# A change to a kernel

A Trainium2 kernel in Tile. Each change is traced through the code before it is run; then its result is given, and at the end why.

## The inputs

From the reference program:

~~~python
kernel_name = 'mk_pixart_seq_d1_seqx_r2_67aa4b'
~~~

The reference program's inputs, by name, type and shape:

~~~text
x: float32 [16, 1024, 512]
ctx_1024: float32 [16, 64, 512]
cond_1024: float32 [16, 512]
L0_xcond_Wq: float32 [512, 512]
L0_xcond_bq: float32 [512]
L0_xcond_Wkv: float32 [512, 1024]
L0_xcond_bkv: float32 [1024]
L0_xcond_Wp: float32 [512, 512]
L0_xcond_bp: float32 [512]
L0_xcond_Wss_q: float32 [512, 1024]
L0_xcond_bss_q: float32 [1024]
L0_xcond_Wss_kv: float32 [512, 1024]
L0_xcond_bss_kv: float32 [1024]
~~~

## The kernel

This version passes the check below. Parts that the changes do not touch are left out, as marked.

~~~python
import math
from contextlib import ExitStack
import concourse.bass as bass
import concourse.tile as tile
from concourse import mybir
from concourse._compat import with_exitstack
from concourse.masks import make_identity
F32 = mybir.dt.float32
AF = mybir.ActivationFunctionType
ALU = mybir.AluOpType
AX = mybir.AxisListType
PSUM = bass.MemoryType.PSUM
P = 128
# ... lines 14 to 32 left out
):
# ... lines 34 to 40 left out
    TB = 512
    NT = TB // P
    BPB = LQ // TB
    NB = B * BPB
    NJ = TB // 32
# ... lines 46 to 48 left out
    const = ctx.enter_context(tc.tile_pool(name="const", bufs=1))
# ... lines 50 to 52 left out
    big = ctx.enter_context(tc.tile_pool(name="big", bufs=1))
# ... lines 54 to 58 left out
    small = ctx.enter_context(tc.tile_pool(name="small", bufs=3))
    ps_s = ctx.enter_context(tc.tile_pool(name="ps_s", bufs=2, space=PSUM))
# ... lines 61 to 63 left out
    ring = [0, 1, 2, 3]
    def bank(name, k=None):
        if k is None:
            k = ring.pop(0)
            ring.append(k)
        return ps_m.tile([P, TB], F32, tag=f"mm{k}", name=name)
    early = opool.tile([P, NC, TB], F32, tag="ot", name="early").rearrange("p c n -> p (c n)")
# ... lines 71 to 76 left out
    x_tiles, r_tiles = {}, {}
    def rows_of(a, i):
        b, s = divmod(i, BPB)
        return a[b, s * TB : (s + 1) * TB, :].rearrange("(t p) h -> p t h", p=P)
    GROUPS = {"A": 0, "B": 1}
    PER = B // len(GROUPS)
    def load_x(i):
# ... lines 84 to 95 left out
        x_tiles[i] = t
    def load_residual(i):
        tag = "r" if i < NB - 1 else "x"
        r = xpool.tile([P, NT, H], F32, tag=tag, name=f"r_{i}")
        nc.sync.dma_start(r, rows_of(x, i))
        r_tiles[i] = r
# ... lines 102 to 121 left out
        at = 0
# ... lines 123 to 131 left out
        at = j * H + m * half
# ... lines 133 to 147 left out
    def load_projection(again=False):
        src = w_p.rearrange("(c p) o -> p c o", p=P)
        if again:
            nc.sync.dma_start(w_p_sb[:, : NC // 2, :], src[:, : NC // 2, :])
        else:
            nc.sync.dma_start(w_p_sb, src)
# ... lines 154 to 164 left out
    pc = bank("pc", 0)
# ... lines 166 to 174 left out
    nc.vector.tensor_tensor(silu_t[:, :, :B], pcv, den, ALU.mult)
# ... lines 176 to 178 left out
    def biases():
        pb = bank("pb", 1)
# ... lines 181 to 186 left out
    def spare(name, half):
        if half == 0:
            spares[name] = ps_s.tile([P, 2, TB], F32, tag="s", name=name)
        return spares[name][:, half, :]
    def scale_shift_rows(name, h):
        if h == 0:
            pss_tiles[name] = [bank(f"ps{k}_kv", 2 + k) if name == "kv" else spare("ss_q", k) for k in range(2)]
# ... lines 194 to 208 left out
    def scale_shift(name, off, h, n=1):
# ... lines 210 to 219 left out
        for j in range(h, h + n):
            both_ = ss[name].rearrange("p (e j c) b -> p e j c b", e=2, j=2)[:, :, j]
            bias = bias_t[:, off : off + 2 * NC].rearrange("p (e j c) -> p e j c", e=2, j=2)
            nc.vector.tensor_tensor(
# ... lines 224 to 226 left out
                ALU.add,
# ... lines 228 to 232 left out
    def rstd_of(mv, n, apart):
        rstd = small.tile([P, 2, n], F32, tag="rstdq", name="rstdq")
# ... lines 235 to 239 left out
        if apart:
            nc.scalar.activation(w, half, AF.Square, scale=2.0)
            nc.scalar.activation(ve, var, AF.Identity, bias=eps_sb)
            nc.scalar.mul(minus, mean, -1.0)
            nc.gpsimd.tensor_tensor(w, ve, w, ALU.mult)
            nc.gpsimd.tensor_scalar(w, w, -1.0, 3.0, ALU.mult, ALU.add)
            nc.gpsimd.tensor_tensor(rstd[:, 0, :], w, half, ALU.mult)
            nc.gpsimd.tensor_tensor(rstd[:, 1, :], rstd[:, 0, :], minus, ALU.mult)
        else:
            tt = nc.vector.scalar_tensor_tensor
            tt(w, half, -4.0, half, ALU.mult, ALU.mult)
            tt(w, var, EPS, w, ALU.add, ALU.mult)
            tt(rstd[:, 0, :], w, 3.0, half, ALU.add, ALU.mult)
            tt(rstd[:, 1, :], rstd[:, 0, :], -1.0, mean, ALU.mult, ALU.mult)
        return rstd
    q_mv, q_rstd = {}, {}
    def q_stats(i, ts=range(NT)):
        if ts[0] == 0:
            q_mv[i] = small.tile([P, NT, 2], F32, tag="mvq", name=f"mvq_{i}")
        for t in ts:
            row_stats(q_mv[i][:, t, :], x_tiles[i][:, t, :])
    def q_stats_two(i, ts, last=False):
        if i not in q_mv:
            q_mv[i] = small.tile([P, NT, 2], F32, tag="mvq", name=f"mvq_{i}")
        mv = q_mv[i]
        for t in ts:
            x = x_tiles[i][:, t, :]
            junk = rpool.tile([P, HPC * TB], F32, tag="spread", name=f"squares_{i}_{t}")[:, :H]
            nc.scalar.activation(junk, x, AF.Identity, scale=1.0 / H, accum_out=mv[:, t, 0:1])
            nc.scalar.activation(
                junk, x, AF.Square, scale=-1.0, bias=mv[:, t, 0:1], accum_out=mv[:, t, 1:2]
            )
    def q_square_mean(i, ts):
        nc.gpsimd.tensor_scalar_mul(q_mv[i][:, ts[0] : ts[-1] + 1, 1], q_mv[i][:, ts[0] : ts[-1] + 1, 1], 1.0 / H)
    def q_scale(i):
        apart = i != "A"
        q_rstd[i] = rstd_of(q_mv.pop(i), NT, apart)
# ... lines 277 to 287 stand in the diff
            row, rstd = x_tiles[i][:, t, :], q_rstd[i]
            if i == "A" and t % 2 == 0:
                nc.vector.tensor_scalar(
                    row, row, rstd[:, 0, t : t + 1], rstd[:, 1, t : t + 1], ALU.mult, ALU.add
                )
            else:
                normalise(row, row, rstd, t)
    def residual(i, ts=range(NT)):
        for t in ts:
            nc.gpsimd.tensor_add(r_tiles[i][:, t, :], r_tiles[i][:, t, :], b_p_sb)
    k_tiles, v_tiles = {}, {}
    xt_tiles, qt_tiles, ht_tiles = {}, {}, {}
    def turn(i, ts):
        if ts[0] == 0:
            ht_tiles[i] = hpool.tile([P, 4, NC, NT, 32], F32, tag="ht", name=f"ht_{i}")
        for t in ts:
            nc.vector.transpose(
                ht_tiles[i][:, :, :, t, :].rearrange("p k c b -> p c k b"),
                x_tiles[i][:, t, :].rearrange("p (c k b) -> p c k b", c=NC, k=4),
            )
        if ts[-1] == NT - 1:
            x_tiles.pop(i)
    def features_tile(i):
        if i in GROUPS:
            pool, tag = (big, "big0") if i == "A" else (qpool, "vb")
            t = pool.tile([P, NC, TB], F32, tag=tag, name=f"xk_{i}", bufs=1)
        else:
            t = qpool.tile([P, 4, NC, NT * 32], F32, tag="xt", name=f"xt_{i}")
        xt_tiles[i] = t
        return t
    def move(i, two=False, ks=range(4)):
        if ks[0] == 0:
            features_tile(i)
        ht, xt = ht_tiles[i], xt_tiles[i]
        if ks[-1] == 3:
            ht_tiles.pop(i)
        for k in ks:
# ... lines 325 to 329 left out
    def turned_features(i, t):
        if t == 0:
            features_tile(i)
        if t < 2:
            spares[i, t] = ps_s.tile([P, 2, TB], F32, tag="s", name=f"pxk_{i}_{t}")
        turned[i, t] = spares[i, t % 2][:, t // 2, :]
        for c in range(NC):
            nc.tensor.transpose(
                turned[i, t][:, c * P : (c + 1) * P], x_tiles[i][:, t, c * P : (c + 1) * P], ident
            )
        if t == NT - 1:
            x_tiles.pop(i)
    turned = {}
    def modulated(i, k, n, eng):
        t = 2 * n if eng is nc.vector else 2 * n + 1
        for c in (2 * k, 2 * k + 1):
            for j in range(2):
# ... lines 347 to 352 left out
                if eng is nc.vector:
                    eng.tensor_scalar(dst, src, scale, shift, ALU.mult, ALU.add)
# ... lines 355 to 357 left out
    def turned_products():
        features_tile(0)
        pxt.extend(spare(f"pxt_{c // 2}", c % 2) for c in range(NC))
        for t in range(NT):
            for c in range(NC):
                nc.tensor.transpose(
                    pxt[c][:, t * P : (t + 1) * P], x_tiles[0][:, t, c * P : (c + 1) * P], ident
                )
        x_tiles.pop(0)
# ... lines 367 to 384 left out
    HO, HT, HC = H // 2, TB // 2, NC // 2
# ... lines 386 to 388 left out
    def column_sums(name, w, tile_, steps=range(4), eng=nc.gpsimd):
        t = wsums[name] = tile_
        for k in steps:
            a, b, op = (
                (column_half(w, 1, 0), column_half(w, 1, 1), ALU.add),
# ... lines 394 to 439 left out
    def seven(i, name, n, banks):
# ... lines 441 to 443 left out
        if new:
            qa[name, k] = bank(f"p{name}_{i}_{n}", banks[k])
# ... lines 446 to 464 left out
    def seed(i, name, banks):
        qa[name, 1] = bank(f"p{name}_{i}_2", banks[1])
        nc.scalar.copy(qa[name, 1], qa[name, 0])
    OUTS = {1: (0, 0, 0), 2: (1, 0, 0), 6: (0, 1, 0), 7: (1, 1, 1), 3: (0, 0, 1)}
    ADDS = {2: (1, 0, 0), 5: (0, 1, 1), 4: (1, 1, 0)}
    def query_product(i, n):
        seven(i, "q", n, (0, 1))
# ... lines 472 to 477 left out
        w, at = w_p_sb if v == 7 else w_q_sb, HO + k % 2 * P
        return w[:, k // 2, at : at + P]
    def weight_quarter_sums(v):
# ... lines 481 to 483 left out
        tt(s(0), w(1, 0), w(1, 1), ALU.add)
# ... lines 485 to 489 left out
    def feature_quarters(i, v, eng=nc.gpsimd):
        tt, x, t = eng.tensor_tensor, feature_quarter(i, v), t_quarters
        tt(t[:, 0:2], x[:, 1, 0:2, :], x[:, 0:2, 0, :], ALU.subtract)
        tt(t[:, 2], x[:, 1, 1, :], t[:, 0], ALU.subtract)
        tt(t[:, 3], x[:, 0, 1, :], t[:, 2], ALU.subtract)
    def quarter_products(i, v, first):
        x, t, k = feature_quarter(i, v), t_quarters, 1 if v == 7 else 0
        w = lambda m, c: weight_quarter(v, m, c)
        s = lambda k: weight_quarter_sum(v, k)
        if first:
            qa["q", k] = bank(f"pq_{i}_{v}", k)
            todo = (
                (0, w(0, 0), x[:, 0, 0, :]),
                (1, s(0), t[:, 0]),
                (2, s(2), t[:, 1]),
                (3, s(1), t[:, 2]),
            )
        else:
            todo = (
                (0, w(0, 1), x[:, 0, 1, :]),
                (1, s(3), x[:, 1, 1, :]),
                (2, w(1, 1), t[:, 3]),
            )
        for q, lhsT, rhs in todo:
            nc.tensor.matmul(
                qa["q", k][:, q * P : (q + 1) * P],
                lhsT=lhsT,
                rhs=rhs,
                start=first and q == 0,
                stop=True,
                skip_group_check=True,
            )
    def quarter_copies(i, v):
        a = qa["q", 1 if v == 7 else 0]
        nc.scalar.copy(t_quarters[:, 0:2], a[:, : 2 * P].rearrange("p (k n) -> p k n", k=2))
    def quarter_adds(i, v):
        a, t, tt = qa["q", 1 if v == 7 else 0], t_quarters, nc.vector.tensor_tensor
        both_ = a[:, P : 3 * P].rearrange("p (k n) -> p k n", k=2)
        tt(t[:, 2], a[:, 3 * P :], t[:, 0], ALU.add)
        tt(both_, both_, t[:, 2:3].to_broadcast([P, 2, P]), ALU.add)
        tt(a[:, 3 * P :], a[:, 2 * P : 3 * P], t[:, 1], ALU.add)
# ... lines 531 to 539 left out
    def query_out(i, n):
        k, m, h = OUTS[n]
        if n == 2:
            qt_tiles[i] = qpool.tile([P, NC, TB], F32, tag="qt", name=f"qt_{i}", bufs=1)
        for o in (2 * m, 2 * m + 1):
            src, dst = places(qt_tiles[i], "q", h, k, o)
            nc.scalar.activation(dst, src, AF.Identity, bias=bq_t[:, o : o + 1])
    def query_added(i, n):
        k, m, h = ADDS[n]
        for o in (2, 3):
            src, dst = places(qt_tiles[i], "q", h, k, o)
            nc.vector.tensor_tensor(dst, src, dst, ALU.add)
    K_all = {g: kvpool.tile([P, NC, TB], F32, tag=f"K{g}", name=f"K_{g}") for g in GROUPS}
    V_all = {g: kvpool.tile([P, PER, 2, P], F32, tag=f"V{g}", name=f"V_{g}") for g in GROUPS}
    for g, at in GROUPS.items():
# ... lines 555 to 563 left out
    def key_added(i, n):
# ... lines 565 to 567 left out
        nc.vector.tensor_tensor(dst, src, dst, ALU.add)
# ... lines 569 to 574 left out
    def value_out(i, n):
# ... lines 576 to 578 left out
        nc.vector.tensor_tensor(dst, src, b.unsqueeze(1).to_broadcast([P, 2, HO]), ALU.add)
    def value_added(i, n):
        k, m, h = ADDS[n]
        src, dst = value_places(i, m, h, k)
        nc.vector.tensor_tensor(dst, src, dst, ALU.add)
# ... lines 584 to 611 left out
    def paired(i):
        return i < NB - 2
    s_tiles, m_tiles = {}, {}
    s_banks = {}
    def score_products(i, z):
        kt, qt = k_tiles[i // BPB], qt_tiles[i]
        pss = [ps_s.tile([P, 2, TB], F32, tag="s", name=f"ps_{i}_{z}_{e}") for e in range(2)]
# ... lines 619 to 630 left out
        if i < NB - 1:
# ... lines 632 to 634 left out
        s_tiles[i, z] = pool.tile([P, HPC, TB], F32, tag=tag, name=f"s_{i}_{z}")
        s_banks[i, z] = pss
    def maximum(i, z, e):
        nc.vector.tensor_reduce(
            m_tiles[i][:, z, 2 * e : 2 * e + 2, :],
            s_banks[i, z][e].rearrange("p r (j a) -> p r j a", a=32),
            AX.X,
            ALU.max,
            apply_transpose=True,
        )
    def copied(i, z, e):
        nc.scalar.copy(s_tiles[i, z][:, 2 * e : 2 * e + 2, :], s_banks[i, z][e])
    def scores(i, z, crossed=False):
        score_products(i, z)
        maximum(i, z, 0)
        copied(i, z, 1 if crossed else 0)
        maximum(i, z, 1)
        copied(i, z, 0 if crossed else 1)
    def both(dst, src, op):
        nc.vector.tensor_reduce(dst, src.rearrange("p z r j -> p (r j) z"), AX.X, op)
    def spread(i, src, name, other=False):
# ... lines 656 to 658 left out
        else:
            t = rpool.tile([P, HPC * TB], F32, tag="spread", name=name)
# ... lines 661 to 663 left out
    def maxima(i):
        m = small.tile([P, HPC * NJ], F32, tag="m", name=f"m_{i}", bufs=2)
        both(m, m_tiles.pop(i), ALU.max)
        mb_tiles[i] = spread(i, m, f"mb_{i}", other=i == NB - 1)
    def subtract(i, eng=nc.gpsimd, zs=(0, 1)):
        for z in zs:
            eng.tensor_tensor(s_tiles[i, z], s_tiles[i, z], mb_tiles[i], ALU.subtract)
    def lowered(i, e):
        rs = slice(2 * e, 2 * e + 2)
        nc.vector.tensor_tensor(
            s_tiles[i, 1][:, rs, :], s_banks[i, 1][e], mb_tiles[i][:, rs, :], ALU.subtract
        )
    def subtract_half(i, z, e):
        rs = slice(2 * e, 2 * e + 2)
        s = s_tiles[i, z][:, rs, :]
        nc.gpsimd.tensor_tensor(s, s, mb_tiles[i][:, rs, :], ALU.subtract)
    l_tiles = {}
    raw_tiles = {}
    def weights(i, z):
        s = p = s_tiles[i, z]
        if z == 1 and paired(i):
            raw_tiles[i] = s
            p = s_tiles[i, z] = big.tile([P, HPC, TB], F32, tag="big3", name=f"p_{i}")
        nc.scalar.activation(p, s, AF.Exp, scale=SCALE)
# ... lines 688 to 691 left out
    def exchanged(i, k):
        s0, s1 = s_tiles[i, 0], s_tiles[i, 1]
        if k == 0:
            raw_tiles[i] = big.tile([P, HPC, TB], F32, tag="big3", name=f"p_{i}")
# ... lines 696 to 704 left out
    def again(i, g):
        at = 64 * g
        nc.scalar.activation(
            s_tiles[i, 0][at + 32 : at + 64], raw_tiles[i][at : at + 32], AF.Exp, scale=SCALE
        )
        if g == 1:
            raw_tiles.pop(i)
    def sums(i, z):
        if z == 0:
            l_tiles[i] = small.tile([P, 2, HPC, NJ], F32, tag="m2", name=f"l2_{i}", bufs=2)
        nc.vector.tensor_reduce(
            l_tiles[i][:, z],
            s_tiles[i, z].rearrange("p r (j a) -> p r j a", a=32),
            AX.X,
            ALU.add,
            apply_transpose=True,
        )
    vb_tiles = {}
    def inverse(i):
        v = small.tile([P, HPC * NJ], F32, tag="v", name=f"v_{i}")
        both(v, l_tiles.pop(i), ALU.add)
        nc.vector.reciprocal(v, v)
        vb_tiles[i] = spread(i, v, f"vb_{i}", other=i == NB - 1)
    def divide(i, eng=nc.gpsimd):
        vb = vb_tiles.pop(i)
        for z in range(2):
            eng.tensor_tensor(s_tiles[i, z], s_tiles[i, z], vb, ALU.mult)
    sum_tiles, lt_tiles, vt_rows = {}, {}, {}
    def total(i):
        if 0 < i < NB - 2:
            t = qpool.tile([P, HPC, TB], F32, tag="vb", name=f"sum_{i}", bufs=1)
        else:
            pool, tag = (xpool, "x") if i else (big, "big2")
            t = pool.tile([P, HPC, TB], F32, tag=tag, name=f"sum_{i}")
        nc.gpsimd.tensor_tensor(t, s_tiles[i, 0], s_tiles[i, 1], ALU.add)
        sum_tiles[i] = t
    def row_total(i):
        lt_tiles[i] = small.tile([P, HPC, NJ], F32, tag="lt", name=f"lt_{i}", bufs=1)
        nc.vector.tensor_reduce(
# ... lines 744 to 746 left out
            ALU.add,
            apply_transpose=True,
        )
    def halves_total(i):
        lt_tiles[i] = small.tile([P, HPC, NJ], F32, tag="lt", name=f"lt_{i}", bufs=1)
        both(lt_tiles[i].rearrange("p r j -> p (r j)"), l_tiles.pop(i), ALU.add)
# ... lines 753 to 770 left out
    def read_rows(i, rs=range(HPC)):
        if rs[0] == 0:
            vb_tiles[i] = qpool.tile([P, NC, TB], F32, tag="vb", name=f"vb_{i}", bufs=1)
        for r in rs:
            src = vt_rows[i][r // 2].rearrange("(c k j) a -> k c (j a)", c=NC, k=2)
            src = src[r % 2 : r % 2 + 1].to_broadcast([32, NC, TB])
# ... lines 777 to 779 left out
    def spread_rows(i, cs=range(NC)):
        n = len(cs)
        v = vt_rows[i][:, cs[0] : cs[-1] + 1, :].rearrange("p c j -> p (c j)")
        if cs[0] == 0:
            vb_tiles[i] = qpool.tile([P, NC, TB], F32, tag="vb", name=f"vb_{i}", bufs=1)
# ... lines 785 to 790 left out
    def divided(i, es=None):
        vb = vb_tiles[i]
        po = po_tiles[i]
        if es is None:
            es = range(len(po))
        if es[0] == 0:
            pool, tag = (big, "big2") if i == NB - 2 else (opool, "ot")
            ot_tiles[i] = pool.tile([P, NC, TB], F32, tag=tag, name=f"ot_{i}")
        ot = ot_tiles[i]
        if es[-1] == len(po) - 1:
            vb_tiles.pop(i)
            po_tiles.pop(i)
        for e in es:
            if len(po) == NC:
                nc.vector.tensor_tensor(ot[:, e, :], po[e], vb[:, e, :], ALU.mult)
            else:
                cs = slice(2 * e, 2 * e + 2)
                nc.vector.tensor_tensor(ot[:, cs, :], po[e], vb[:, cs, :], ALU.mult)
    po_tiles, ot_tiles = {}, {}
    def mix(i, apart=True, ks=(None,) * NC):
        vt = v_tiles[i // BPB]
        if apart:
            pairs = [ps_s.tile([P, 2, TB], F32, tag="s", name=f"po_{i}_{e}") for e in range(2)]
            po = [pairs[c // 2][:, c % 2, :] for c in range(NC)]
            po_tiles[i] = pairs
        else:
            po = [bank(f"po_{i}_{c}", ks[c]) for c in range(NC)]
            po_tiles[i] = po
        for z in range(2):
            p = s_tiles.pop((i, z))
            if paired(i):
                for r in range(HPC):
                    for g in range(2):
                        rows = slice(64 * g, 64 * g + 64)
                        nc.tensor.matmul(
                            po[2 * g + z][32 * r : 32 * r + 32, :],
                            lhsT=vt[rows, z, 32 * r : 32 * r + 32],
                            rhs=p[rows, r, :],
                            start=True,
                            stop=True,
                        )
                continue
            for r in range(HPC):
                for c in range(NC):
                    rows = slice(32 * c, 32 * c + 32)
                    nc.tensor.matmul(
                        po[c][32 * r : 32 * r + 32, :],
                        lhsT=vt[rows, z, 32 * r : 32 * r + 32],
                        rhs=p[rows, r, :],
                        start=(z == 0),
                        stop=(z == 1),
                    )
    def mixed(i, es=(0, 1)):
        if es[0] == 0:
            if i == NB - 2:
                ot = hpool.tile([P, 4, NC, NT, 32], F32, tag="ht", name=f"ot_{i}")
                ot_tiles[i] = ot.rearrange("p k c t b -> p k (c t b)")
            else:
                ot_tiles[i] = opool.tile([P, NC, TB], F32, tag="ot", name=f"ot_{i}")
        n = NC // len(po_tiles[i])
        for e in es:
            for c in range(2 * e, 2 * e + 2, n):
                dst = ot_tiles[i][:, c : c + n, :] if n > 1 else ot_tiles[i][:, c, :]
                nc.scalar.copy(dst, po_tiles[i][c // n])
    pp_tiles = {}
    def project(i, t, later=False):
        pp = bank(f"pp_{i}_{t}")
        for c in range(NC):
            nc.tensor.matmul(
                pp,
                lhsT=ot_tiles[i][:, c, t * P : (t + 1) * P],
                rhs=w_p_sb[:, c, :],
                start=(c == 0),
                stop=(c == NC - 1),
            )
        pp_tiles[i, t] = pp
        if not later:
            projected(i, t)
    def projected(i, t):
        r = r_tiles[i]
        nc.vector.tensor_add(r[:, t, :], pp_tiles.pop((i, t)), r[:, t, :])
        nc.sync.dma_start(rows_of(out, i)[:, t, :], r[:, t, :])
        if t == NT - 1:
            r_tiles.pop(i)
    wt = {}
    def half_weights(k, o):
        return w_p_sb[:, k * HC : (k + 1) * HC, o * HO : (o + 1) * HO]
    def weight_sums():
        tt = nc.gpsimd.tensor_tensor
        WT = wt[0] = wpool.tile([P, 4, HC, HO], F32, tag="WT", name="WT")
        tt(WT[:, 0], half_weights(0, 1), half_weights(1, 1), ALU.add)
        tt(WT[:, 1], WT[:, 0], half_weights(0, 0), ALU.subtract)
        tt(WT[:, 2], half_weights(0, 0), half_weights(0, 1), ALU.subtract)
        tt(WT[:, 3], half_weights(1, 0), WT[:, 1], ALU.subtract)
    b_first, b_second = b_p_sb[:, :HO], b_p_sb[:, HO:]
# ... lines 886 to 900 stand in the diff
        k = acc_bank(i, 1 if k == 2 else 7)
        acc[k] = bank(f"pp_{i}_{k}", k)
        b = b.unsqueeze(1).to_broadcast([P, 2, HO])
        nc.scalar.copy(acc[k].rearrange("p (t h) -> p t h", t=2), b)
# ... lines 905 to 912 stand in the diff
    def row_sum(i, k, eng=nc.gpsimd):
        tt = eng.tensor_tensor
        if k == 0:
            s1_tiles[i] = opool.tile([P, HC, HT], F32, tag="s1", name=f"s1_{i}")
            tt(s1_tiles[i], half_rows(i, 1, 0), half_rows(i, 0, 0), ALU.subtract)
        elif k == 1:
            tt(half_rows(i, 1, 0), half_rows(i, 1, 1), half_rows(i, 1, 0), ALU.subtract)
        elif k == 2:
            s2_tiles[i] = opool.tile([P, HC, HT], F32, tag="s2", name=f"s2_{i}")
            tt(s2_tiles[i], half_rows(i, 1, 1), s1_tiles[i], ALU.subtract)
        else:
            tt(half_rows(i, 0, 1), half_rows(i, 0, 1), s2_tiles[i], ALU.subtract)
    def row_sums(i, n):
        for k in (2 * n, 2 * n + 1):
            row_sum(i, k)
    def product(i, n):
        rows, cols = {
            1: (lambda: half_rows(i, 0, 0), lambda: half_weights(0, 0)),
            2: (lambda: half_rows(i, 0, 1), lambda: half_weights(1, 0)),
            3: (lambda: half_rows(i, 1, 1), lambda: wt[0][:, 3]),
            4: (lambda: half_rows(i, 0, 1), lambda: half_weights(1, 1)),
            5: (lambda: s1_tiles[i], lambda: wt[0][:, 0]),
            6: (lambda: s2_tiles[i], lambda: wt[0][:, 1]),
            7: (lambda: half_rows(i, 1, 0), lambda: wt[0][:, 2]),
# ... lines 937 to 943 stand in the diff
                if i == NB - 1 and n in (1, 6, 5, 3):
                    to = z_halves[t][:, :HO]
                else:
                    to = acc[k][:, t * HO : (t + 1) * HO]
                nc.tensor.matmul(
                    to,
                    lhsT=rows[:, c, t * P : (t + 1) * P],
                    rhs=cols[:, c, :],
                    start=n == 2 and (i, 2) not in seeded and t == 0 and c == 0,
                    stop=c == HC - 1,
                    skip_group_check=True,
                )
    first_sums = const.tile([P, 3, P], F32, name="first_sums")
    seventh_sums, inner_bias = [], {}
    zero = const.tile([P, 1], F32, name="zero")
    nc.vector.memset(zero, 0.0)
    def inner_weight(v, m, c):
        w = w_p_sb if v == 1 else wt[0][:, 2]
        return w[:, c, m * P : (m + 1) * P]
    def inner_sum(v, k):
        if k == 2:
            return inner_weight(v, 1, 0)
        k = (0, 1, None, 2)[k]
        if v == 1:
            return first_sums[:, k]
        return seventh_sums[0] if k == 2 else b_second[:, k * P : (k + 1) * P]
    def inner_weight_sums(v):
        w = lambda m, c: inner_weight(v, m, c)
        s = lambda k: inner_sum(v, k)
        tt = nc.gpsimd.tensor_tensor
        if v == 7:
            seventh_sums.append(const.tile([P, P], F32, tag="ident", name="seventh_sums"))
        tt(s(0), w(1, 0), w(1, 1), ALU.add)
        tt(s(1), s(0), w(0, 0), ALU.subtract)
# ... lines 978 to 987 left out
    def inner_biased(i, v):
        k = acc_bank(i, v)
        acc[k] = bank(f"pp_{i}_{k}", k)
        nc.scalar.copy(acc[k][:, :HO], inner_bias[v])
        nc.scalar.copy(acc[k][:, HO:], zero.to_broadcast([P, HO]))
# ... lines 993 to 996 left out
    def inner_quarters(i, v, eng=nc.gpsimd):
        if v == 1:
            t = opool.tile([P, 4, P], F32, tag="s2", name=f"first_{i}")
        else:
            t = rpool.tile([P, HPC * TB], F32, tag="spread", name=f"seventh_{i}")
# ... lines 1002 to 1007 left out
    def inner_products(i, v, first):
# ... lines 1009 to 1024 left out
        for q, rhs, lhsT in todo:
            nc.tensor.matmul(
                acc[acc_bank(i, v)][:, q * P : (q + 1) * P],
# ... lines 1028 to 1033 left out
    def inner_copies(i, v):
        a = acc[acc_bank(i, v)].rearrange("p (k e n) -> p k e n", k=2, e=2)
        nc.scalar.copy(inner_tiles[i, v][:, 0:2], a[:, :, 0, :])
    def inner_adds(i, v):
        a, t, tt = acc[acc_bank(i, v)], inner_tiles[i, v], nc.vector.tensor_tensor
        both_ = a[:, P : 3 * P].rearrange("p (k n) -> p k n", k=2)
        tt(t[:, 2], a[:, 3 * P :], t[:, 0], ALU.add)
        tt(both_, both_, t[:, 2:3].to_broadcast([P, 2, P]), ALU.add)
        tt(a[:, 3 * P :], a[:, P : 2 * P], t[:, 1], ALU.add)
    def added(i, n):
        m, o = {1: (0, 0), 2: (0, 0), 6: (0, 1), 7: (1, 1), 5: (1, 1), 4: (0, 1), 3: (1, 0)}[n]
        r = r_tiles[i][:, 2 * m : 2 * m + 2, o * HO : (o + 1) * HO]
        k = acc_bank(i, n)
        if i < NB - 1 or n not in (1, 6, 5, 3):
            a = acc[k].rearrange("p (t h) -> p t h", t=2)
        if i == NB - 1:
            for ts in ((0,), (1,)) if n in (1, 6, 5, 3) else ((0, 1),):
                src = z_halves[ts[0]][:, :HO].unsqueeze(1) if len(ts) == 1 else a
                ts = slice(ts[0], ts[-1] + 1)
                nc.vector.tensor_add(r[:, ts, :], src, r[:, ts, :])
                if n == 5 and ts.start == 0:
                    continue
                if n == 5:
                    ts = slice(0, 2)
                if n in (2, 3, 4, 5):
                    dst = rows_of(out, i)[:, 2 * m : 2 * m + 2, o * HO : (o + 1) * HO]
                    nc.sync.dma_start(dst[:, ts, :], r[:, ts, :])
            return
        nc.vector.tensor_add(r, a, r)
        if n in (3, 4):
            nc.sync.dma_start(
                rows_of(out, i)[:, 2 * m : 2 * m + 2, :], r_tiles[i][:, 2 * m : 2 * m + 2, :]
            )
    w_k_sums = big.tile([P, 4, HC, HO], F32, tag='big2', name='w_k_sums')
    warm = bank('warm', 1)
# ... lines 1069 to 1072 left out
    q_stats('A', (0,))
    q_stats('A', (1,))
    q_stats('A', (2,))
    load_scale_shift('kv', w_ss_kv, 1)
    q_stats('A', (3,))
    q_scale('A')
    load_context_weights(1, 0)
    hidden('A', (0,))
# ... lines 1081 to 1085 left out
    hidden('A', (2,))
    hidden('A', (1,))
    turned_features('A', 1)
    hidden('A', (3,))
# ... lines 1090 to 1118 left out
    q_stats(0, (0,))
# ... lines 1120 to 1122 left out
    q_stats(0, (1,))
    q_stats(0, (2,))
    scale_shift_rows('q', 0)
    q_stats(0, (3,))
# ... lines 1127 to 1129 left out
    hidden(0, (1,))
    hidden(0, (2,))
    hidden(0, (0,))
# ... lines 1133 to 1141 left out
    hidden(0, (3,))
    scale_shift('q', 0, 0, 2)
    context_product('A', 'k', 5)
    q_stats('B', (0,))
    q_stats('B', (1,))
    q_stats('B', (2,))
# ... lines 1148 to 1155 left out
    q_stats('B', (3,))
# ... lines 1157 to 1164 left out
    hidden('B', (0,))
    hidden('B', (1,))
    context_out('A', 'k', 3)
    turned_features('B', 0)
    hidden('B', (3,))
    feature_sums(0, nc.gpsimd, (0,))
    context_out('A', 'v', 2)
    hidden('B', (2,))
# ... lines 1173 to 1178 left out
    q_stats(1, (0,))
    q_stats(1, (1,))
    query_product(0, 1)
    q_stats(1, (2,))
# ... lines 1183 to 1187 left out
    q_stats(1, (3,))
# ... lines 1189 to 1194 left out
    hidden(1, (0,))
    modulated('B', 0, 1, nc.vector)
    hidden(1, (2,))
    turn(1, (0,))
    context_product('A', 'v', 5)
    hidden(1, (1,))
    turn(1, (1,))
    load_projection()
# ... lines 1203 to 1205 left out
    hidden(1, (3,))
    query_out(0, 2)
# ... lines 1208 to 1211 left out
    query_out(0, 6)
# ... lines 1213 to 1216 left out
    q_stats(2, (0,))
    q_stats(2, (1,))
    move(1, two=True, ks=(0,))
    q_stats(2, (2,))
    move(1, two=True, ks=(1,))
    query_out(0, 7)
    q_stats(2, (3,))
    move(1, two=True, ks=(2,))
    modulated('B', 1, 1, nc.vector)
    move(1, two=True, ks=(3,))
    q_scale(2)
    modulated('B', 1, 1, nc.scalar)
    query_added(0, 5)
    load_x(3)
    context_out('A', 'v', 5)
    hidden(2, (0,))
    query_product(0, 4)
    context_out('A', 'v', 4)
    hidden(2, (1,))
    query_product(0, 3)
    hidden(2, (2,))
# ... lines 1238 to 1240 left out
    query_out(0, 3)
    query_added(0, 4)
# ... lines 1243 to 1249 left out
    hidden(2, (3,))
# ... lines 1251 to 1256 left out
    maximum(0, 0, 1)
# ... lines 1258 to 1260 left out
    copied(0, 0, 1)
    turn(2, (3,))
    load_x(4)
    move(2, ks=(0,))
    maximum(0, 0, 0)
    copied(0, 0, 0)
    move(2, ks=(1,))
# ... lines 1268 to 1270 left out
    move(2, ks=(2,))
    context_product('B', 'k', 2)
    feature_sums('B', nc.gpsimd, (2,))
    move(2, ks=(3,))
    q_stats(3, (0,))
    q_stats(3, (1,))
    feature_sums(1, nc.gpsimd, (2,))
    q_stats(3, (2,))
    context_out('B', 'k', 2)
    score_products(0, 1)
    q_stats(3, (3,))
# ... lines 1282 to 1284 left out
    copied(0, 1, 0)
    maximum(0, 1, 1)
    maximum(0, 1, 0)
    query_product(1, 6)
    q_scale(3)
    query_out(1, 2)
    context_product('B', 'k', 6)
    feature_sums('B', nc.gpsimd, (3,))
    hidden(3, (0,))
    context_product('B', 'k', 7)
    context_out('B', 'k', 6)
    hidden(3, (1,))
    context_product('B', 'k', 5)
    maxima(0)
    copied(0, 1, 1)
    context_out('B', 'k', 7)
    q_stats(4, (0,))
    query_out(1, 6)
    context_out('B', 'k', 5)
    query_product(1, 7)
    subtract(0, zs=(0,))
    subtract(0, zs=(1,))
# ... lines 1307 to 1310 left out
    hidden(3, (2,))
    turn(3, (0,))
    turn(3, (1,))
    hidden(3, (3,))
    turn(3, (2,))
    weights(0, 0)
    nc.gpsimd.tensor_tensor(b_diff, b_second, b_first, ALU.subtract)
    query_out(1, 7)
    value_move('A', (1,))
    query_added(1, 5)
    weights(0, 1)
# ... lines 1322 to 1324 left out
    q_stats(4, (1,))
    total(0)
    q_stats(4, (2,))
    scale_features(2, (1,))
    q_stats(4, (3,))
    context_out('B', 'k', 4)
    query_product(1, 3)
    move(3, ks=(0,))
    query_out(1, 3)
    scale_features(2, (2,))
    query_product(1, 4)
    query_added(1, 4)
    move(3, ks=(1,))
# ... lines 1338 to 1347 left out
    move(3, ks=(2,))
    maximum(1, 0, 0)
    copied(1, 0, 1)
    copied(1, 0, 0)
    maximum(1, 0, 1)
    context_product('B', 'v', 6)
    again(0, 0)
    move(3, ks=(3,))
    context_product('B', 'v', 7)
    hidden(4, (2,))
# ... lines 1358 to 1361 left out
    maximum(1, 1, 1)
    maximum(1, 1, 0)
# ... lines 1364 to 1366 left out
    again(0, 1)
    feature_sums(2, nc.gpsimd, (1,))
    context_product('B', 'v', 5)
    maxima(1)
    copied(1, 1, 1)
    context_out('B', 'v', 5)
    copied(1, 1, 0)
# ... lines 1374 to 1376 left out
    hidden(4, (0,))
    scale_features(3, (1,))
    mix(0)
    load_residual(0)
    feature_sums(2, nc.gpsimd, (3,))
    subtract(1, zs=(0,))
    q_stats(5, (0,))
    subtract(1, zs=(1,))
    value_move('B', (3,))
    q_stats(5, (1,))
    query_product(2, 2)
    q_stats(5, (2,))
# ... lines 1389 to 1392 left out
    load_residual(1)
    query_out(2, 2)
# ... lines 1395 to 1397 left out
    hidden(4, (1,))
    scale_features(3, (2,))
    weights(1, 0)
    query_product(2, 7)
    spread_rows(0)
    divided(0)
    query_out(2, 6)
# ... lines 1405 to 1407 left out
    query_out(2, 7)
    query_product(2, 4)
    query_added(2, 5)
# ... lines 1411 to 1414 left out
    weights(1, 1)
    total(1)
    swapped(1)
    biased(0, 2)
    query_added(2, 4)
    feature_sums(3, nc.gpsimd, (1,))
    query_out(2, 3)
    q_stats(5, (3,))
    hidden(4, (3,))
    q_scale(5)
    turn(4, (2,))
    product(0, 1)
    added(0, 1)
    score_products(2, 0)
    copied(2, 0, 0)
    feature_sums(3, nc.gpsimd, (2,))
    maximum(2, 0, 1)
    copied(2, 0, 1)
    hidden(5, (2,))
    product(0, 2)
    query_product(3, 1)
    query_seed(3)
    maximum(2, 0, 0)
# ... lines 1438 to 1442 left out
    added(0, 2)
    query_product(3, 2)
    move(4, ks=(0,))
    again(1, 0)
    inverse_rows(1)
    weight_sums()
    move(4, ks=(1,))
    move(4, ks=(2,))
    biased(0, 3)
    maximum(2, 1, 1)
    maximum(2, 1, 0)
    maxima(2)
    product(0, 7)
    move(4, ks=(3,))
    row_sums(0, 1)
    product(0, 6)
    again(1, 1)
    hidden(5, (0,))
    subtract(2, zs=(0,))
    added(0, 7)
    product(0, 4)
    hidden(5, (1,))
    added(0, 6)
    q_stats(6, (0,))
    query_out(3, 2)
    query_out(3, 6)
    product(0, 5)
    q_stats(6, (1,))
    q_stats(6, (2,))
    q_stats(6, (3,))
    added(0, 5)
    feature_sums(3, nc.gpsimd, (3,))
    spread_rows(1)
    copied(2, 1, 1)
    copied(2, 1, 0)
    mix(1)
    product(0, 3)
    added(0, 4)
    subtract(2, zs=(1,))
    weights(2, 0)
    added(0, 3)
    divided(1)
# ... lines 1485 to 1488 left out
    hidden(5, (3,))
    query_product(3, 7)
    query_out(3, 7)
    query_product(3, 5)
    query_added(3, 5)
    weights(2, 1)
    query_product(3, 4)
    biased(1, 2)
    product(1, 1)
# ... lines 1498 to 1500 left out
    added(1, 1)
# ... lines 1502 to 1504 left out
    product(1, 2)
    total(2)
    feature_quarters(4, 1)
    query_product(3, 3)
    query_added(3, 4)
    swapped(2)
    added(1, 2)
    feature_sums(4, nc.gpsimd, (0,))
    biased(1, 3)
    row_total(2)
    move(5, ks=(0,))
    row_sums(1, 1)
    query_out(3, 3)
    feature_sums(4, nc.gpsimd, (1,))
    q_scale(6)
    feature_sums(4, nc.gpsimd, (2,))
    weight_quarter_sums(7)
    move(5, ks=(1,))
    product(1, 7)
    move(5, ks=(2,))
    inverse_rows(2)
    feature_sums(4, nc.gpsimd, (3,))
    move(5, ks=(3,))
    load_residual(2)
    for i in range(3, NB - 2):
        a, b, n, f = (i - 1, i - 2, i + 1, i + 2)
        score_products(i, 0)
        maximum(i, 0, 0)
        quarter_products(n, 1, True)
        product(b, 6)
        copied(i, 0, 1)
        maximum(i, 0, 1)
        quarter_copies(n, 1)
        copied(i, 0, 0)
        score_products(i, 1)
        quarter_adds(n, 1)
        quarter_products(n, 1, False)
        added(b, 6)
        feature_quarters(n, 7)
        again(a, 0)
        query_seed(n)
        again(a, 1)
# ... lines 1547 to 1554 stand in the diff
        copied(i, 1, 1)
        added(b, 7)
        quarter_products(n, 7, True)
# ... lines 1558 to 1564 stand in the diff
        added(b, 5)
        product(b, 4)
        product(b, 3)
        quarter_adds(n, 7)
        quarter_products(n, 7, False)
        spread_rows(a)
        added(b, 4)
# ... lines 1572 to 1588 stand in the diff
        if i < NB - 3:
            turn(i + 3, (0,))
        biased(a, 2)
        if i < NB - 3:
            turn(i + 3, (1,))
        product(a, 1)
        weights(i, 0)
        query_product(n, 4)
        weights(i, 1)
        output_seed(a)
        if i < NB - 3:
            turn(i + 3, (2,))
        product(a, 2)
        if i < NB - 3:
            turn(i + 3, (3,))
        row_sum(a, 1)
        query_added(n, 5)
        total(i)
        if i + 3 < NB and i < NB - 5:
            load_x(i + 5)
        swapped(i)
        query_product(n, 3)
        if i + 3 < NB:
            move(i + 3, ks=(0,))
        if i + 3 < NB:
            move(i + 3, ks=(1,))
        row_sum(a, 2)
        if i + 4 < NB:
            q_stats(i + 4, (2,))
        scale_features(f, (2,))
        if i + 3 < NB:
            move(i + 3, ks=(2,))
        if i + 4 < NB:
            q_stats(i + 4, (3,))
# ... lines 1623 to 1636 stand in the diff
        row_total(i)
        inverse_rows(i)
        if i + 3 < NB:
            move(i + 3, ks=(3,))
        load_residual(i)
        row_sum(a, 3)
        feature_sums(f, nc.gpsimd, (2,))
        feature_sums(f, nc.gpsimd, (3,))
# ... lines 1645 to 1769 stand in the diff
    added(z, 4)
    added(z, 3)
_INS = [
    "x",
    "ctx_1024",
    "cond_1024",
    "L0_xcond_Wq",
    "L0_xcond_bq",
    "L0_xcond_Wkv",
    "L0_xcond_bkv",
    "L0_xcond_Wp",
    "L0_xcond_bp",
    "L0_xcond_Wss_q",
    "L0_xcond_bss_q",
    "L0_xcond_Wss_kv",
    "L0_xcond_bss_kv",
]
_OUTS = [((16, 1024, 512), "float32")]
def kernel(**inputs):
    import numpy as _np
    import concourse.bacc as _bacc
    import concourse.tile as _tile
    from concourse import mybir as _mybir
    from concourse.bass_utils import run_bass_kernel_spmd as _run
    nc = _bacc.Bacc("TRN2", target_bir_lowering=False, num_devices=1)
    arrays, args = {}, []
    for name in _INS:
        a = _np.ascontiguousarray(inputs[name])
        arrays[f"in_{name}_dram"] = a
        args.append(nc.dram_tensor(f"in_{name}_dram", a.shape, _mybir.dt.from_np(a.dtype), kind="ExternalInput").ap())
    for i, (shape, dtype) in enumerate(_OUTS):
        dt = _mybir.dt.from_np(_np.dtype(dtype))
        args.append(nc.dram_tensor(f"out_{i}_dram", shape, dt, kind="ExternalOutput").ap())
    with _tile.TileContext(nc) as tc:
# ... lines 1804 to 1806 left out
~~~

## The check

Each version is built for the chip and then run in the instruction-level simulator with its race detector on. The run must end, and the outputs must be finite and agree with the reference within bounds. A version can fail by a data race, a semaphore race, a deadlock, NaN or inf, wrong values, a read of memory that it has not written, or a refusal by the build. The simulator fills memory that was never written with NaN and refuses most reads of bytes that still belong to an earlier tile. Tile gives a tile its slot at its first write; tiles of one tag take their slots in the order in which the code first writes them, while other ready work may be reordered; a deadlock over slots is found when the kernel is built. The race detector takes semaphore waits and drains, with what follows from them, as order. Queue order serves between TensorE's matmuls and transposes, except in the row-tile case below; on another engine it does not order a compute instruction's write after an earlier compute instruction's read, whatever the distance. It also counts as data races, when nothing orders them, two engines on one PSUM bank and 32-partition quadrant, reads included; two matmuls from different row tiles of one tiling mode into one bank and quadrant; and two Pool instructions in which different Q7 cores both read or both write the same 16 partitions, the cores being counted from each operand's start partition. A wait on an engine's compute instruction covers its earlier compute instructions. Most reads of SBUF or PSUM bytes last written under another tensor's name are refused, padding included.

## Change 1, to the kernel above

~~~diff
--- before.py
+++ after.py
@@ -277,11 +277,6 @@
     def normalise(dst, src, rstd, j):
         nc.scalar.activation(
             dst, src, AF.Identity, bias=rstd[:, 1, j : j + 1], scale=rstd[:, 0, j : j + 1]
-        )
-    def hidden_apart(i, t):
-        row, rstd = x_tiles[i][:, t, :], q_rstd[i]
-        nc.gpsimd.tensor_scalar(
-            row, row, rstd[:, 0, t : t + 1], rstd[:, 1, t : t + 1], ALU.mult, ALU.add
         )
     def hidden(i, ts):
         for t in ts:
@@ -886,15 +881,17 @@
     b_diff = const.tile([P, HO], F32, name="b_diff")
     acc = {}
     def acc_bank(i, n):
-        if n == 2 and i >= NB - 2:
-            return 1 if i == NB - 2 else 3
-        return (2 if n in (1, 6, 5, 3) else 3) - (2 if i == NB - 1 else 0)
+        if i == NB - 1 and n == 2:
+            return 4
+        return (2 if n in (1, 6, 5, 3) else 3) - (2 if i in (NB - 3, NB - 1) else 0)
     z_halves = []
     def biased(i, k):
         b = b_first if k == 2 else b_diff
         if i == NB - 1 and k == 2:
+            pair = ps_s.tile([P, 2, TB], F32, tag="s", name=f"pp_{i}_0b")
             z_halves.append(bank(f"pp_{i}_0", 0))
-            z_halves.append(ps_s.tile([P, 2, TB], F32, tag="s", name=f"pp_{i}_0b")[:, 0, :])
+            z_halves.append(pair[:, 0, :])
+            acc[4] = pair[:, 1, :]
             for h in z_halves:
                 nc.scalar.copy(h[:, :HO], b)
             return
@@ -905,8 +902,9 @@
     seeded = set()
     def output_seed(i):
         seeded.add((i, 2))
-        acc[3] = bank(f"pp_{i}_2", 3)
-        nc.scalar.copy(acc[3], acc[2])
+        k = acc_bank(i, 2)
+        acc[k] = bank(f"pp_{i}_2", k)
+        nc.scalar.copy(acc[k], acc[acc_bank(i, 1)])
     s1_tiles, s2_tiles = {}, {}
     def half_rows(i, m, k):
         return ot_tiles[i][:, k * HC : (k + 1) * HC, m * HT : (m + 1) * HT]
@@ -937,7 +935,7 @@
         }[n]
         rows, cols = rows(), cols()
         k = acc_bank(i, n)
-        if n == 2 and (i, 2) not in seeded:
+        if n == 2 and (i, 2) not in seeded and k < 4:
             acc[k] = bank(f"pp_{i}_{n}", k)
         for t in range(2):
             for c in range(HC):
@@ -1547,8 +1545,8 @@
         product(b, 5)
         maximum(i, 1, 1)
         maximum(i, 1, 0)
+        copied(i, 1, 0)
         maxima(i)
-        lowered(i, 0)
         query_product(n, 2)
         query_out(n, 2)
         query_product(n, 6)
@@ -1558,7 +1556,7 @@
         query_out(n, 6)
         subtract(i, zs=(0,))
         if i + 4 < NB:
-            q_stats_two(i + 4, (0,))
+            q_stats(i + 4, (0,))
         if i + 4 < NB:
             q_stats(i + 4, (1,))
         quarter_copies(n, 7)
@@ -1572,17 +1570,17 @@
         if i < NB - 3:
             hidden(i + 3, (3,))
         if i < NB - 3:
-            hidden_apart(i + 3, 1)
+            hidden(i + 3, (1,))
         added(b, 3)
         mix(a)
         if i < NB - 3:
-            hidden_apart(i + 3, 0)
+            hidden(i + 3, (0,))
         query_product(n, 5)
         if i < NB - 3:
             hidden(i + 3, (2,))
         divided(a, (0,))
         query_out(n, 7)
-        subtract_half(i, 1, 1)
+        subtract(i, zs=(1,))
         divided(a, (1,))
         row_sum(a, 0)
         scale_features(f, (3,))
@@ -1623,14 +1621,12 @@
         scale_features(f, (0,))
         added(a, 2)
         scale_features(f, (1,))
-        if f < NB - 1:
+        if f < NB:
             feature_quarters(f, 1)
         biased(a, 3)
         query_added(n, 4)
         feature_sums(f, nc.gpsimd, (0,))
         query_out(n, 3)
-        if i + 4 < NB:
-            q_square_mean(i + 4, range(1))
         if i + 4 < NB:
             q_scale(i + 4)
         feature_sums(f, nc.gpsimd, (1,))
@@ -1645,125 +1641,144 @@
         product(a, 7)
         if i == NB - 3:
             load_residual(NB - 1)
-    y, z = (NB - 2, NB - 1)
-    ring[:] = [1, 0]
-    load_projection(again=True)
+    y, z = NB - 2, NB - 1
     score_products(y, 0)
     maximum(y, 0, 0)
+    quarter_products(z, 1, True)
+    product(y - 2, 6)
+    copied(y, 0, 1)
     maximum(y, 0, 1)
-    product(y - 2, 6)
+    quarter_copies(z, 1)
     copied(y, 0, 0)
-    query_product(z, 1)
-    copied(y, 0, 1)
     score_products(y, 1)
+    quarter_adds(z, 1)
+    quarter_products(z, 1, False)
+    added(y - 2, 6)
+    feature_quarters(z, 7)
     query_seed(z)
+    product(y - 2, 5)
+    maximum(y, 1, 1)
+    maximum(y, 1, 0)
+    again(y - 1, 0)
+    again(y - 1, 1)
+    maxima(y)
+    lowered(y, 0)
+    lowered(y, 1)
     query_product(z, 2)
-    added(y - 2, 6)
-    maximum(y, 1, 0)
-    maximum(y, 1, 1)
+    query_out(z, 2)
     query_product(z, 6)
-    maxima(y)
+    added(y - 2, 7)
+    quarter_products(z, 7, True)
+    query_out(z, 6)
     subtract(y, zs=(0,))
-    again(y - 1, 0)
-    query_out(z, 2)
-    query_product(z, 7)
-    query_out(z, 6)
+    quarter_copies(z, 7)
+    added(y - 2, 5)
+    product(y - 2, 4)
+    product(y - 2, 3)
+    quarter_adds(z, 7)
+    quarter_products(z, 7, False)
+    added(y - 2, 4)
+    added(y - 2, 3)
     query_product(z, 5)
     query_out(z, 7)
+    weights(y, 0)
     query_product(z, 4)
+    weights(y, 1)
     query_added(z, 5)
+    total(y)
     query_product(z, 3)
-    product(y - 2, 5)
-    again(y - 1, 1)
     query_added(z, 4)
-    added(y - 2, 7)
-    copied(y, 1, 0)
+    query_out(z, 3)
     spread_rows(y - 1)
-    copied(y, 1, 1)
-    subtract(y, zs=(1,))
-    query_out(z, 3)
+    mix(y - 1)
+    divided(y - 1, (0,))
+    divided(y - 1, (1,))
+    row_sum(y - 1, 0)
+    biased(y - 1, 2)
     score_products(z, 0)
-    weights(y, 0)
-    added(y - 2, 5)
-    product(y - 2, 3)
+    product(y - 1, 1)
     maximum(z, 0, 0)
     copied(z, 0, 1)
-    weights(y, 1)
-    total(y)
-    product(y - 2, 4)
-    residual(y - 1)
     copied(z, 0, 0)
     maximum(z, 0, 1)
-    added(y - 2, 3)
-    added(y - 2, 4)
-    mix(y - 1, apart=False, ks=(2, 3, 1, 0))
-    divided(y - 1)
+    output_seed(y - 1)
     score_products(z, 1)
     maximum(z, 1, 0)
     maximum(z, 1, 1)
+    copied(z, 1, 1)
+    maxima(z)
+    copied(z, 1, 0)
+    product(y - 1, 2)
+    row_sum(y - 1, 1)
+    row_sum(y - 1, 2)
     row_total(y)
-    copied(z, 1, 1)
     inverse_rows(y)
-    maxima(z)
-    biased(y, 2)
-    copied(z, 1, 0)
-    project(y - 1, 0)
+    load_residual(y)
     subtract(z, zs=(0,))
-    project(y - 1, 1)
-    load_residual(y)
-    biased(y, 3)
+    subtract(z, zs=(1,))
+    added(y - 1, 2)
+    biased(y - 1, 3)
+    row_sum(y - 1, 3)
+    product(y - 1, 6)
+    product(y - 1, 7)
+    weights(z, 0)
+    added(y - 1, 6)
+    sums(z, 0)
+    product(y - 1, 5)
     mix(y)
     spread_rows(y)
-    divided(y)
-    project(y - 1, 2, later=True)
-    weights(z, 0)
-    projected(y - 1, 2)
-    sums(z, 0)
-    project(y - 1, 3, later=True)
-    product(y, 1)
-    added(y, 1)
-    subtract(z, zs=(1,))
+    divided(y, (0,))
+    divided(y, (1,))
+    added(y - 1, 7)
+    added(y - 1, 5)
+    row_sum(y, 0)
     weights(z, 1)
     sums(z, 1)
-    row_sum(y, 0)
     halves_total(z)
     inverse_rows(z)
-    product(y, 2)
+    biased(y, 2)
+    product(y - 1, 4)
+    product(y, 1)
+    product(y - 1, 3)
+    added(y - 1, 4)
+    added(y - 1, 3)
+    output_seed(y)
+    row_sum(y, 1)
     row_sum(y, 2)
-    row_sum(y, 1)
-    product(y, 6)
-    product(y, 7)
-    row_sum(y, 3)
-    added(y, 6)
-    product(y, 5)
-    added(y, 7)
-    added(y, 5)
-    added(y, 2)
-    biased(z, 3)
-    projected(y - 1, 3)
     spread_rows(z, (0, 1))
     spread_rows(z, (2, 3))
     mix(z)
     divided(z, (0,))
     divided(z, (1,))
+    product(y, 2)
+    product(y, 6)
+    added(y, 2)
+    biased(y, 3)
+    row_sum(y, 3)
+    added(y, 6)
+    product(y, 5)
+    product(y, 7)
+    added(y, 5)
     biased(z, 2)
-    product(y, 3)
-    product(y, 4)
-    added(y, 4)
+    biased(z, 3)
     product(z, 1)
     row_sum(z, 0, nc.vector)
+    added(y, 7)
+    product(y, 4)
     product(z, 2)
     row_sum(z, 2, nc.vector)
     added(z, 1)
+    product(y, 3)
+    added(y, 4)
     product(z, 6)
     row_sum(z, 1)
+    added(y, 3)
     product(z, 7)
     added(z, 6)
     row_sum(z, 3)
     added(z, 7)
     product(z, 5)
     added(z, 2)
-    added(y, 3)
     product(z, 4)
     added(z, 5)
     product(z, 3)
~~~

### Trace

1. The hunks in order.
 - `hidden_apart` is removed.
 - `acc_bank`: block 29 (NB-3) now gets banks 0/1, block 30 gets 2/3, block 31 gets 0/1, and its product 2 gets key 4.
 - `biased`: the ps_s `pair` keeps half 0 in `z_halves` and half 1 as `acc[4]`.
 - `output_seed`: banks come from `acc_bank`.
 - `product`: no `bank()` call for k = 4.
 - Loop: `copied(i,1,0)` replaces `lowered(i,0)`; `q_stats` replaces `q_stats_two` and `q_square_mean`; `hidden` replaces `hidden_apart`; `subtract(i, zs=(1,))` replaces `subtract_half`; `feature_quarters` now also runs for f = 31.
 - Tail: rewritten. Block 29 uses the seven products, not `project`. The second `load_projection`, `residual(y-1)` and the ring reset are gone.

2. Sizes: B = 16, BPB = 2, NB = 32, NC = 4, y = 30, z = 31, HO = HT = 256, HC = 2.

3. Statistics. `q_stats_two` left a sum of squares in `mv[:, 0, 1]`, and `q_square_mean(…, range(1))` scaled it by 1/H. Both go, and tile 0 now takes `row_stats` like tiles 1 to 3. `q_stats(i+4,(0,))` satisfies `ts[0] == 0` and allocates `mvq` before tile 1 writes. `hidden` sends rows 0 and 1 to `normalise`, the same scale and bias on ScalarE. These hunks agree.

4. Is any half of `s_tiles[i,1]` lowered twice or never? In the loop `copied(i,1,0)` and `copied(i,1,1)` fill both halves, and one `subtract(i, zs=(1,))` covers both. In the tail `lowered(y,0)` and `lowered(y,1)` write both halves from PSUM already subtracted, after `maxima(y)`, and only `subtract(y, zs=(0,))` follows. For z both halves are copied and `subtract` runs for 0 and 1. Each half is lowered exactly once.

5. Query of z by quarters. `feature_quarters(f,1)` at i = 29 gives f = 31 and sits before `feature_sums(f, …, (0,))`, as for every other f. The tail then runs quarter products 1, copies, second products, adds, `feature_quarters(z,7)`, seed, 2, 6, quarters 7, 5, 4, 3. That is the loop's order. `weight_quarter_sum` for v = 7 reads `w_p_sb[:, k // 2, HO + …]`, the block of `half_weights(0, 1)`. Would the removed reload be missed? Only `project` reads that block as projection weights; `product` uses (0,0), (1,0), (1,1) and `wt[0]`. No `project` call is left in the tail, and with no reload the query weights stay there for z. The body of `feature_quarter` is left out.

6. Block 29 in banks 0/1. `biased(y-1,2)` takes bank 0 after `query_out(z,3)`, the last reader of the query accumulators. Product 1 adds to bank 0. `output_seed` takes k = `acc_bank(29,2)` = 1 and copies `acc[0]`. Product 2 adds there, `added(…,2)` reads `acc[1]`, then `biased(…,3)` makes a new bank 1 tile. Product 6 goes to bank 0 and is added before product 5; product 7 goes to bank 1 and is added before product 4; product 3 follows `added(…,5)`. The sums are P1+P2; P1+P6 plus P7+P4; P7 plus P1+P6+P5; and P1+P6+P5+P3. The bias is b_first, plus b_diff for the second column half. So the dropped `residual(y-1)` leaves no bias missing.

7. Are the written bits set where ScalarE seeded? The Trainium skill's PSUM page says a matmul without `first_mm` adds only where the bit is set, and ScalarE writes change none. Banks 0/1 last held query products. `quarter_products` starts once at q = 0 and then writes four 128-column blocks over 128 partitions, so all 512 columns are set; the later products go on without any printed clear (`seven`'s flags are left out). Banks 2/3 carry block 28's full products into block 30. Bank 0 for `z_halves[0]` and bank 1 for `biased(z,3)` follow block 29. `pair[:, 0, :]` lies in a ps_s bank that mix filled across all columns and four quadrants.

8. `acc[4]`. The pair is [128, 2, 512] fp32, 4096 bytes per partition, so half 1 is one whole 2 KiB bank. Product 2 of z is not seeded, so `start` holds at t = 0, c = 0 and clears that bank alone. t0,c1 adds; t1,c0 finds clear bits and overwrites; t1,c1 adds. All 512 columns are written before `added(z,2)` reads `acc[4]` rearranged to [P, 2, 256]. The start cannot clear half 0, which is a different bank. Bias for (0,0) arrives through `added(z,1)`. ScalarE on half 0 and TensorE on half 1 are on different banks.

9. Blocks 30 and 31. y: bias, 1, seed to bank 3, 2, 6, `added` 2, bias 3, `added` 6, 5, 7, `added` 5, `added` 7, 4, 3. Each add precedes the next accumulation in its bank. The output DMA at n = 4 follows adds 2 and 6; the one at n = 3 follows 7 and 5. z: `added` 1 before product 6, 6 before 5, 7 before 4, 5 before 3. The DMA at n = 2 follows add 1, and at n = 5 follows add 7. `row_sum(·,3)` comes after product 2 in all three blocks, `row_sum(·,1)` after `row_sum(·,0)`.

10. Can slots form a cycle? ps_s tiles go: scores y0, y1, mix(29), scores z0, z1, mix(30), mix(31), pair. Each group's readers (maximum, copied or lowered, divided) are issued before the next group needs both slots; `maxima(y)` rests on the maxima alone, so `lowered` is not blocked. vb, with one buffer, goes 29, 30, 31, each divided before the next spread. s1 of y follows product(29,5), s2 of y follows product(29,6); the same holds for z against y. ot of z follows product(29,3). r of 30 can take r of 28, whose last add was issued earlier. `lt` of y is consumed by `inverse_rows(y)` before `halves_total(z)`. The pool and tag for z's score tiles are left out; `copied(z,1,1)` now precedes `row_total(y)`, but that reduction depends only on y's weights.

11. `mix(y-1)` now uses ps_s pairs. `po[2*g+z]` receives only row tile g, so no bank sees two row tiles, and `divided` takes the two-pair branch with halves 0 and 1.

12. Forecast: no fault follows from the printed lines. The riskiest new access is the seeded accumulation of block 29 in banks 0/1, closed by quarter products that set every column's bit; next is `acc[4]`, closed by the pair spanning two whole banks. What is left is doubt about omitted helper bodies.

Verdict before the run: it passes the check (chance of passing: 83 in 100).

### Result

The version passed the check.

## Why change 1 passed

A near version deadlocked:

~~~text
DeadlockException: Deadlock detected!
Tile s_30_1_8829 (needed by I-8852, InstTensorTensor from kernel.py::668) is waiting for a slot of tag 'big1' of pool 'big' (bufs=1); all of that tag's slots are held by s_29_1_8609.
If the tiles on a line above must be live at the same time, raise bufs= for their tag or give some of them another tag.
  line 1818, in kernel: with _tile.TileContext(nc) as tc:
~~~

From that version to this one:

~~~diff
--- before.py
+++ after.py
@@ -1660,4 +1660,6 @@
     maximum(y, 1, 1)
     maximum(y, 1, 0)
+    again(y - 1, 0)
+    again(y - 1, 1)
     maxima(y)
     lowered(y, 0)
@@ -1688,6 +1690,4 @@
     query_added(z, 4)
     query_out(z, 3)
-    again(y - 1, 0)
-    again(y - 1, 1)
     spread_rows(y - 1)
     mix(y - 1)
~~~

The weakest place is the slot that `lowered(y, 0)` needs. It is the first write of s_30_1, and the message puts that tile in tag 'big1' of pool 'big' with bufs=1, held by s_29_1. For block 29, `weights` runs `raw_tiles[i] = s` and puts the exponentials in a new 'big3' tile. s_29_1 therefore stays alive until `again(y - 1, 1)`, the last printed reader of `raw_tiles`, which it pops.

This version issues `again(y - 1, 0)` and `again(y - 1, 1)` before `maxima(y)` and `lowered(y, 0)`, so the holder's readers stand ahead of the claimant.

The near version differs only in placing both calls after `query_out(z, 3)`. Its message shows an InstTensorTensor waiting for that slot. Likely cycle, since the message names only the waiter and the holder: `again` then stood on ScalarE behind `weights(y, 1)`, which reads s_30_1, and behind query outputs whose inputs need VectorE work issued after `lowered`.

The bufs=1 limit comes from the message, and the lifetime from the code.

The seeded sums and `acc[4]` hold as traced.

On a chip. No chip run of this version is shown, and a pass in the simulator leaves that open.

The trace in hindsight. The pass was forecast, but no step examined the place where the near version broke. Step 10 decided on slots.

Step 10 is false in "`maxima(y)` rests on the maxima alone, so `lowered` is not blocked": `lowered` also needs the slot of s_29_1, held until `again(y - 1, 1)`.

Step 5 is false in "copies, second products, adds": the tail runs `quarter_copies(z, 1)`, `quarter_adds(z, 1)`, then `quarter_products(z, 1, False)`. It is also false in "Only `project` reads that block as projection weights": `weight_sums` reads `half_weights(0, 1)` too, before any reload.

Steps 5, 7 and 10 leaned on left-out bodies, flags or tags. The pass settles, for the simulator, the doubts over the written bits, `acc[4]`, the missing reload and z's score slots.

To carry over. When a loop's tail is rewritten, find for each single-buffer tile the last reader of the previous block's tile, here the delayed `again`. Check that it is issued before the next block's first write and before work that depends on that write.
